# A change to a kernel

A Trainium2 kernel in Tile. Each change is traced through the code before it is run; then its result is given, and at the end why.

## The inputs

The reference program's inputs, by name, type and shape:

~~~text
x: float32 [6250, 160]
src: int32 [200000]
dst: int32 [200000]
edge_attr_10: float32 [200000, 10]
edge_attr_4: float32 [200000, 4]
edge_attr_64: float32 [200000, 64]
node_vec1: float32 [6250, 1]
node_vec1_n2: float32 [6250, 1]
node_vec1_n3: float32 [6250, 1]
L0_gnn_Ws_sc_a: float32 [64, 64]
L0_gnn_Wv_sc_a: float32 [32, 32]
L0_gnn_Ws_sc_c: float32 [64, 64]
L0_gnn_Wv_sc_c: float32 [32, 32]
L0_gnn_Ws_l1_a: float32 [64, 64]
L0_gnn_Wv_l1_a: float32 [32, 32]
L0_gnn_Ws_l1_c: float32 [64, 64]
L0_gnn_Wv_l1_c: float32 [32, 32]
L0_gnn_W_fc1: float32 [10, 100]
L0_gnn_W_fc2: float32 [100, 192]
L0_gnn_Ws_l2_a: float32 [96, 96]
L0_gnn_Wv_l2_a: float32 [96, 96]
L0_gnn_Ws_l2_c: float32 [96, 96]
L0_gnn_Wv_l2_c: float32 [96, 96]
L0_gnn_Ws_l3: float32 [96, 64]
L0_gnn_Wv_l3: float32 [96, 32]
L1_gnn_lin1_ws: float32 [64, 64]
L1_gnn_lin1_wv: float32 [32, 32]
L1_gnn_fc_w1: float32 [64, 64]
L1_gnn_fc_w2: float32 [64, 224]
L1_gnn_sc_ws: float32 [64, 96]
L1_gnn_sc_wv: float32 [32, 32]
L1_gnn_lin2_ws: float32 [96, 96]
L1_gnn_lin2_wv: float32 [128, 32]
~~~

## The kernel

This version passes the check below.

~~~python
import math
from contextlib import ExitStack
import concourse.bass as bass
import concourse.tile as tile
from concourse import mybir
from concourse.masks import make_identity
from concourse._compat import with_exitstack
F32 = mybir.dt.float32
I32 = mybir.dt.int32
AF = mybir.ActivationFunctionType
OP = mybir.AluOpType
AX = mybir.AxisListType
ET = mybir.EngineType
P = 128
N = 6250
E = 200000
S, V = 64, 32
D = S + 3 * V
NB = (N + P - 1) // P
NT = (E + P - 1) // P
W = 32
TMIN, TMAX = 3, 12
NP = NB * P + W
CH = 48
EC = 8
BG = 4
ZERO = 8
ROWS = P * NB + P
EPS = 1e-5
C_S = math.sin(math.pi / 8.0)
C_X = math.cos(math.pi / 8.0)
def plan():
    groups, t = [], 0
    while t < NT:
        n = TMAX
        while n > TMIN:
            u = (t + n) / NT
            if 8 * n * u + u * math.sqrt(P * n) / 4 <= W - 1.4:
                break
            n -= 1
        n = min(n, NT - t)
        groups.append((t, n))
        t += n
    return groups
GROUPS = plan()
NG = len(GROUPS)
def ready():
    after = []
    for b in range(NB - 1):
        u = math.sqrt(P * (b + 1) / N)
        e = E * u + 4.5 * math.sqrt(E * u * (1 - u)) + 64
        after.append(next((g for g, (t, _) in enumerate(GROUPS) if t * P >= e), NG))
    return after + [NG]
READY = ready()
def zeroed(g):
    b = ZERO + 4 + (GROUPS[g][0] + GROUPS[g][1] - 1) // 4
    return NP if b >= NB else b * P
def rows_of(b):
    return min(P, N - b * P)
def edges_of(t):
    return min(P, E - t * P)
@with_exitstack
def kernel_body(ctx: ExitStack, tc: tile.TileContext, a, out):
    nc = tc.nc
    const = ctx.enter_context(tc.tile_pool(name="const", bufs=1))
    prologue = ExitStack()
    pre = prologue.enter_context(tc.tile_pool(name="pre", bufs=1))
    work = prologue.enter_context(tc.tile_pool(name="first", bufs=2))
    psum = ctx.enter_context(tc.tile_pool(name="psum", bufs=2, space=bass.MemoryType.PSUM))
    dram = ctx.enter_context(tc.tile_pool(name="dram", bufs=1, space=bass.MemoryType.DRAM))
    pair = [psum.tile([P, 512], F32, name=f"pair{k}", bufs=1) for k in range(2)]
    tail_n, tail_e = N - (NB - 1) * P, E - (NT - 1) * P
    table = [dram.tile([N, D], F32, name=f"table{i}") for i in range(2)]
    xmid = dram.tile([N, D], F32, name="xmid")
    xself = dram.tile([N, 192], F32, name="xself")
    SLOTS = (448, 640)
    acc = [dram.tile([ROWS, SLOTS[i]], F32, name=f"acc{i}") for i in range(2)]
    sm = const.tile([P, 4, NP], F32, name="sm")
    sr = const.tile([P, NP], F32, name="sr")
    def zero(b):
        c = slice(b * P, b * P + P if b < NB - 1 else NP)
        nc.vector.memset(sm[:, :, c], 0.0)
        nc.vector.memset(sr[:, c], 0.0)
    pinned = [True]
    def matmul(*args, **kw):
        r = nc.tensor.matmul(*args, **kw)
        if pinned[0]:
            tc.keep_in_program_order(r)
    def transpose(*args):
        r = nc.tensor.transpose(*args)
        if pinned[0]:
            tc.keep_in_program_order(r)
    chunks = [range(b, min(b + BG, NB - 1)) for b in range(0, NB - 1, BG)] + [range(NB - 1, NB)]
    xs = []
    for bs in chunks:
        x = work.tile([P, BG, D], F32, name="xg", bufs=len(chunks))
        if bs[0] < NB - 1:
            nc.sync.dma_start(x, a["x_main"][:, bs[0]:bs[-1] + 1, :])
        else:
            nc.sync.dma_start(x[:tail_n, 0, :], a["x_tail"])
        xs.append(x)
    first = (const.tile([P, CH, 1], I32, name="src0"), const.tile([P, CH, 4], F32, name="ea0"))
    nc.sync.dma_start(first[0], a["src_main"][:, :CH, :])
    nc.sync.dma_start(first[1], a["ea_main"][:, :CH, :])
    def spread(t, s, v, n, q):
        nc.vector.memset(t, 0.0)
        q.dma_start(t[0:S, 0:n], a[s])
        for k in range(2):
            q.dma_start(t[S + k * V:S + k * V + V, n + k * V:n + k * V + V], a[v])
    l1 = pre.tile([P, 2, P], F32, name="l1")
    l1z = pre.tile([P, 2, V], F32, name="l1z")
    spread(l1[:, 0], "Ws_l1_a", "Wv_l1_a", S, nc.scalar)
    spread(l1[:, 1], "Ws_l1_c", "Wv_l1_c", S, nc.scalar)
    ident = const.tile([P, P], F32, name="ident")
    make_identity(nc, ident)
    for j, (k, q) in enumerate((("a", nc.scalar), ("c", nc.gpsimd))):
        for r in range(0, P, V):
            q.dma_start(l1z[r:r + V, j, :], a[f"Wv_l1_{k}"])
    nv = const.tile([P, NB, 3], F32, name="nv")
    nc.gpsimd.dma_start(nv[:, :NB - 1, :], a["nv_main"])
    nc.gpsimd.dma_start(nv[:tail_n, NB - 1, :], a["nv_tail"])
    fold = const.tile([P, W], F32, name="fold")
    nc.vector.tensor_reduce(fold, ident.rearrange("p (c w) -> p w c", w=W), AX.X, OP.add)
    rest = [const.tile([P, P], F32, name=f"rest{k}") for k in range(3)]
    for t in rest:
        nc.vector.memset(t, 0.0)
    iota = const.tile([P, W], F32, name="iota")
    nc.gpsimd.iota(iota, pattern=[[1, W]], base=0, channel_multiplier=0,
                   allow_small_or_imprecise_dtypes=True)
    d = a["dst"]
    base = const.tile([1, NG], I32, name="base")
    segments, g0 = [], 0
    while g0 < NG:
        g1 = g0
        while g1 < NG and GROUPS[g1][1] == GROUPS[g0][1]:
            g1 += 1
        segments.append((g0, g1))
        g0 = g1
    for g0, g1 in segments:
        t0, n = GROUPS[g0]
        nc.gpsimd.dma_start(base[:, g0:g1], bass.AP(tensor=d.tensor, offset=d.offset + t0 * P,
                                                    ap=[[0, 1], [n * P, g1 - g0]]))
    raw = pre.tile([P, NT], I32, name="raw")
    nc.gpsimd.memset(raw[:, NT - 1:], 0)
    nc.gpsimd.dma_start(raw[:, :NT - 1], a["dst_main"][:, :, 0])
    nc.gpsimd.dma_start(raw[:tail_e, NT - 1:], a["dst_tail"])
    fc1 = [const.tile([P, 100], F32, name="fc1_0"), const.tile([P, P], F32, name="fc1_1")]
    for t in fc1:
        nc.gpsimd.memset(t, 0.0)
    nc.gpsimd.dma_start(fc1[0][0:10], a["W_fc1"])
    fc2 = [const.tile([100, 192], F32, name="fc2_0"), const.tile([P, 224], F32, name="fc2_1")]
    for c0, at, n in ((64, 0, 64), (0, 64, 64), (128, 128, 64)):
        nc.gpsimd.dma_start(fc2[0][:, at:at + n], a["W_fc2"][:, c0:c0 + n])
    w23 = pre.tile([96, 480], F32, name="w23")
    at = 0
    for k, n in (("Ws_l2_a_t", 96), ("Ws_l2_c_t", 96), ("Ws_l3", S),
                 ("Wv_l2_a_t", 96), ("Wv_l2_c_t", 96), ("Wv_l3", V)):
        nc.gpsimd.dma_start(w23[:, at:at + n], a[k])
        at += n
    rm0 = const.tile([96, 4, 2, S + V], F32, name="rm0")
    rr0 = const.tile([64, 2, 2 * V], F32, name="rr0")
    rm1 = const.tile([P, 4, 192], F32, name="rm1")
    rr1 = const.tile([P, 192], F32, name="rr1")
    for t in (rm0, rr0, rm1, rr1):
        nc.gpsimd.memset(t, 0.0)
    limits = pre.tile([1, 2, NG], F32, name="limits")
    nc.gpsimd.memset(limits[:, 0], 0.0)
    for b, g in enumerate(READY):
        if g < NG:
            nc.gpsimd.memset(limits[:, 0, g:min(READY[b + 1], NG)], float(P * (b + 1)))
    g0 = 0
    while g0 < NG:
        g1 = g0
        while g1 < NG and zeroed(g1) == zeroed(g0):
            g1 += 1
        nc.gpsimd.memset(limits[:, 1, g0:g1], float(zeroed(g0) - W))
        g0 = g1
    eps = const.tile([P, 1], F32, name="eps")
    nc.gpsimd.memset(eps, EPS)
    def turn_nodes(bs, x):
        m, n = len(bs), rows_of(bs[0])
        p = psum.tile([P, 512], F32, name="pw", bufs=3)
        for j in range(m):
            transpose(p[:, j * P:j * P + n], x[:n, j, 0:P], ident[:n, :n])
        last = work.tile([P, BG * V], F32, name="xz")
        nc.vector.tensor_copy(last[:n, :m * V].rearrange("p (j d) -> p j d", d=V), x[:n, 0:m, P:D])
        z = pair[0][:, 0:P]
        transpose(z[:m * V, :n], last[:n, :m * V], ident[:n, :n])
        xt = work.tile([P, BG * P], F32, name="xt", bufs=2)
        zt = work.tile([P, P], F32, name="zt", bufs=2)
        w = (m - 1) * P + n
        if (bs[0] // BG) % 2:
            nc.scalar.activation(xt[:, :w], p[:, :w], AF.Copy)
        else:
            nc.vector.tensor_copy(xt[:, :w], p[:, :w])
        nc.scalar.activation(zt[:m * V, :n], z[:m * V, :n], AF.Copy)
        return xt, zt
    def send_nodes(bs, xt, zt):
        n = rows_of(bs[0])
        rows = work.tile([P, BG, D], F32, name="rg", bufs=2)
        qs = []
        for j in range(len(bs)):
            tag, k = (("pg", 2), ("pn", 1), ("pg", 2), (None, 0))[j]
            p = psum.tile([P, 512], F32, name=tag, bufs=k) if tag else pair[1]
            q = p[:n, :2 * D].rearrange("p (w d) -> p w d", w=2)
            matmul(q[:, :, 0:P], xt[:, j * P:j * P + n], l1, start=True, stop=True)
            qs.append(q)
        for j, q in enumerate(qs):
            v = slice(j * V, j * V + V)
            matmul(q[:, :, P:D], zt[v, :n], l1z[v], start=True, stop=True,
                   tile_position=(j * V, 0))
        for j, (b, q) in enumerate(zip(bs, qs)):
            t = rows[:n, j, :]
            nc.scalar.activation(t, q[:, 0, :], AF.Copy, scale=nv[:n, b, 0:1])
            nc.vector.scalar_tensor_tensor(t, q[:, 1, :], nv[:n, b, 1:2], t,
                                           op0=OP.mult, op1=OP.add)
        if n == P:
            nc.sync.dma_start(
                table[0][bs[0] * P:(bs[-1] + 1) * P, :].rearrange("(j p) d -> p j d", p=P),
                rows[:, :len(bs), :])
        else:
            nc.sync.dma_start(table[0][bs[0] * P:N, :], rows[:n, 0, :])
    ones = pre.tile([1, P], F32, name="ones")
    nc.vector.memset(ones, 1.0)
    off = const.tile([P, NT], F32, name="off")
    flag = const.tile([1, 1], I32, name="flag")
    over = pre.tile([P, 1], F32, name="over")
    tops = pre.tile([1, 2], F32, name="tops")
    def check():
        basef = pre.tile([1, NG], F32, name="basef")
        nc.vector.tensor_copy(basef, base)
        nc.vector.tensor_copy(off, raw)
        p = psum.tile([P, 512], F32, name="pw", bufs=3)
        matmul(p[:, :NG], ones, basef, start=True, stop=True)
        for g0, g1 in segments:
            t0, n = GROUPS[g0]
            m = g1 - g0
            o = off[:, t0:t0 + m * n].rearrange("p (g t) -> p g t", t=n)
            nc.vector.tensor_tensor(o, o, p[:, g0:g1, None].to_broadcast([P, m, n]), OP.subtract)
        nc.vector.memset(off[tail_e:, NT - 1:], 0.0)
        ends = pre.tile([P, 2], F32, name="ends")
        nc.vector.tensor_reduce(ends[:, 0:1], off, AX.X, OP.max)
        nc.vector.tensor_reduce(ends[:, 1:2], off, AX.X, OP.min)
        nc.vector.tensor_scalar(ends[:, 0:1], ends[:, 0:1], float(W - 1), None, op0=OP.subtract)
        nc.vector.scalar_tensor_tensor(over, ends[:, 1:2], -1.0, ends[:, 0:1],
                                       op0=OP.mult, op1=OP.max)
        nc.vector.tensor_tensor(limits[:, 0], limits[:, 0], basef, OP.subtract)
        nc.vector.tensor_tensor(limits[:, 1], basef, limits[:, 1], OP.subtract)
        nc.vector.tensor_reduce(tops[:, 1:2], limits, AX.XY, OP.max)
    def checked():
        p = pair[0]
        transpose(p[:1, :P], over, ident)
        nc.vector.tensor_reduce(tops[:, 0:1], p[:1, :P], AX.X, OP.max)
        top = pre.tile([1, 1], F32, name="top")
        nc.vector.tensor_reduce(top, tops, AX.X, OP.max)
        nc.vector.tensor_scalar(flag, top, 0.0, None, op0=OP.is_le)
    previous = None
    for c, (bs, x) in enumerate(zip(chunks, xs)):
        now = bs, turn_nodes(bs, x)
        if previous:
            send_nodes(previous[0], *previous[1])
        previous = now
        if c == 5:
            check()
    send_nodes(previous[0], *previous[1])
    checked()
    r2, r3 = 1.0 / math.sqrt(2.0), 1.0 / math.sqrt(3.0)
    nc.vector.tensor_scalar(fc2[0][:, 160:], fc2[0][:, 160:], r3, None, op0=OP.mult)
    for b in range(ZERO):
        zero(b)
    wsc = [const.tile([P, 2, P], F32, name="wsc"), const.tile([V, 2, V], F32, name="wscz")]
    for j, k in enumerate("ac"):
        spread(wsc[0][:, j], f"Ws_sc_{k}", f"Wv_sc_{k}", S, nc.sync)
        nc.sync.dma_start(wsc[1][:, j], a[f"Wv_sc_{k}"])
    who = [const.tile([P, 288], F32, name="who"), const.tile([V, 2 * V], F32, name="whoz")]
    spread(who[0][:, 0:P], "lin1_ws", "lin1_wv", S, nc.sync)
    spread(who[0][:, P:], "sc_ws", "sc_wv", 96, nc.sync)
    nc.sync.dma_start(who[1][:, 0:V], a["lin1_wv"])
    nc.sync.dma_start(who[1][:, V:], a["sc_wv"])
    r32 = 1.0 / math.sqrt(32.0)
    for o, f in ((who[0][:S], 0.125), (who[0][S:], r32), (who[1], r32)):
        nc.vector.tensor_scalar(o, o, f, None, op0=OP.mult)
    own = const.tile([P, NB, 2], F32, name="own")
    gets = const.tile([P, NB, 2], F32, name="gets")
    half = const.tile([P, NB, 1], F32, name="half")
    for n, bs in ((P, slice(0, NB - 1)), (tail_n, slice(NB - 1, NB))):
        nc.vector.tensor_scalar(own[:n, bs], nv[:n, bs, 0:2], C_S, None, op0=OP.mult)
        nc.vector.tensor_scalar(half[:n, bs], nv[:n, bs, 0:1], 0.5, None, op0=OP.mult)
        m = bs.stop - bs.start
        nc.vector.scalar_tensor_tensor(
            gets[:n, bs], nv[:n, bs, 0:2], C_X / 4.0, nv[:n, bs, 2:3].to_broadcast([n, m, 2]),
            op0=OP.mult, op1=OP.mult)
    p = psum.tile([P, 512], F32, name="pw", bufs=3)
    q = p[:96, :192].rearrange("p (j d) -> p j d", j=2)
    for j in range(2):
        for o, w, m in ((q[:, j, 0:S], w23[:, j * 96:j * 96 + 96], w23[:, 192:256]),
                        (q[:, j, S:], w23[:, 256 + j * 96:352 + j * 96], w23[:, 448:480])):
            matmul(o, w, m, start=True, stop=True)
        for k in range(2):
            matmul(p[k * V:k * V + V, 192 + j * V:224 + j * V],
                   w23[:, 320 + j * 96:352 + j * 96], w23[:, 448:480], start=True, stop=True,
                   tile_position=(0, k * V))
    nc.vector.tensor_copy(rm0[0:64, 0, :, 0:S], q[0:64, :, 0:S])
    nc.vector.tensor_copy(rm0[64:96, 0, :, S:], q[64:96, :, S:])
    for c, at_c, at_d in ((1, (32, 64), 0), (2, (0, 64), 32), (3, (0, 32), 64)):
        for k, r in enumerate(at_c):
            nc.vector.tensor_copy(rm0[r:r + 32, c, :, S:], q[32 * k:32 * k + 32, :, S:])
        nc.vector.tensor_copy(rm0[at_d:at_d + 32, c, :, 0:S], q[64:96, :, 0:S])
    for k in range(2):
        nc.vector.tensor_copy(
            rr0[k * V:k * V + V, :, k * V:k * V + V],
            p[k * V:k * V + V, 192:256].rearrange("p (j d) -> p j d", j=2))
    nc.sync.dma_start(fc1[0][64:74], a["W_fc1"])
    nc.sync.dma_start(fc1[1][:64, :64], a["fc_w1"])
    nc.sync.dma_start(fc1[1][64:, 64:], a["fc_w1"])
    for r in (0, 64):
        for c0, at, n in ((64, 0, 64), (0, 64, 64), (128, 128, 96)):
            nc.sync.dma_start(fc2[1][r:r + 64, at:at + n], a["fc_w2"][:, c0:c0 + n])
    for at, n, f in ((0, 160, 0.125), (160, 32, r3 / 8), (192, 32, r2 / 8)):
        nc.vector.tensor_scalar(fc2[1][:, at:at + n], fc2[1][:, at:at + n], f, None, op0=OP.mult)
    vx, vy, vz = (slice(96 + c * V, 96 + (c + 1) * V) for c in range(3))
    ss = slice(0, 96)
    l2s, l2v = a["lin2_ws"], a["lin2_wv"]
    A0, A1, C0, C1, B, Dd, F = (l2s[0:32], l2s[32:64], l2v[0:32], l2v[32:64], l2v[64:96], l2s[64:96],
                                l2v[96:128])
    rows = (((B, vx), (A0, ss), (B, vy), (A1, ss), (B, vz)),
            ((C0, vx), (F, vz), (C1, vx), (Dd, ss), (F, vy)),
            ((F, vz), (C0, vy), (C1, vy), (F, vx), (Dd, ss)),
            ((F, vy), (Dd, ss), (C0, vz), (F, vx), (C1, vz)))
    pieces = []
    for c, parts in enumerate(rows):
        pieces += [(rm1[32 * k:32 * k + 32, c, v], w) for k, (w, v) in enumerate(parts[:4])]
        pieces.append((rr1[32 * c:32 * c + 32, parts[4][1]], parts[4][0]))
    for o, i in pieces:
        nc.sync.dma_start(o, i)
    fs, fv = 0.25 / math.sqrt(96.0), 0.25 / math.sqrt(128.0)
    for o, f in ((rm1[:, :, 0:96], fs), (rm1[:, :, 96:], fv), (rr1[:, 0:96], fs),
                 (rr1[:, 96:], fv), (rm1[32:64, 1, vz], -1.0), (rm1[96:128, 2, vx], -1.0),
                 (rm1[0:32, 3, vy], -1.0)):
        nc.vector.tensor_scalar(o, o, f, None, op0=OP.mult)
    prologue.close()
    def turned(x, work, tag, bufs):
        n = x.shape[0]
        p = psum.tile([P, 512], F32, name=tag, bufs=bufs)
        transpose(p[:, 0:n], x[:, 0:P], ident[:n, :n])
        transpose(p[:V, P:P + n], x[:, P:D], ident[:n, :n])
        xt = work.tile([P, 2, P], F32, name="xt")
        nc.scalar.activation(xt[:, 0, :n], p[:, 0:n], AF.Copy)
        nc.scalar.activation(xt[:V, 1, :n], p[:V, P:P + n], AF.Copy)
        return xt
    def mixed(xt, n, w, tag, bufs):
        p = psum.tile([P, 512], F32, name=tag, bufs=bufs)
        q = p[:n, :2 * D].rearrange("p (w d) -> p w d", w=2)
        matmul(q[:, :, 0:P], xt[:, 0, :n], w[0], start=True, stop=True)
        matmul(q[:, :, P:D], xt[:V, 1, :n], w[1], start=True, stop=True)
        return q
    def normed(y, mv):
        n = y.shape[0]
        nc.vector.bn_stats(mv[:n, 2:8], y)
        nc.vector.bn_aggr(mv[:n, 0:2], mv[:n, 2:8])
        nc.scalar.activation(mv[:n, 1:2], mv[:n, 1:2], AF.Sqrt, bias=eps[:n])
        nc.vector.reciprocal(mv[:n, 1:2], mv[:n, 1:2])
        nc.vector.tensor_scalar(y, y, mv[:n, 0:1], mv[:n, 1:2], op0=OP.subtract, op1=OP.mult)
    def second_nodes(b, work, clear):
        n = rows_of(b)
        rows = slice(b * P, b * P + n)
        st = {}
        def fetch():
            x = st["x"] = work.tile([P, D], F32, name="nx", bufs=5)
            nc.sync.dma_start(x[:n], a["x_main"][:, b, :] if b < NB - 1 else a["x_tail"])
        def self_part():
            st["xs"] = turned(st["x"][:n], work, "pn", 1)
        def self_mix():
            x = st["x"]
            q = mixed(st["xs"], n, wsc, "pn", 1)
            for k in range(2):
                nc.vector.scalar_tensor_tensor(x[:n], q[:, k, :], own[:n, b, k:k + 1], x[:n],
                                               op0=OP.mult, op1=OP.add)
        def summed():
            p = psum.tile([P, 512], F32, name="pn", bufs=1)
            q = p[:n, :2 * D].rearrange("p (w d) -> p w d", w=2)
            for c in range(4):
                l = sm[:96, c, rows]
                if c < 2:
                    matmul(q[:, :, 0:S + V], l, rm0[:, c], start=(c == 0), stop=False)
                else:
                    v = S + (c - 1) * V
                    matmul(q[:, :, 0:S], l, rm0[:, c, :, 0:S], start=False, stop=False)
                    matmul(q[:, :, v:v + V], l, rm0[:, c, :, S:], start=False, stop=False)
            matmul(q[:, :, S + V:D], sr[:64, rows], rr0, start=False, stop=True)
            y = st["x"][:n]
            for k in range(2):
                nc.vector.scalar_tensor_tensor(y, q[:, k, :], gets[:n, b, k:k + 1], y,
                                               op0=OP.mult, op1=OP.add)
            mv = work.tile([P, 8], F32, name="mv")
            normed(y, mv)
        def turn():
            st["xt"] = turned(st["x"][:n], work, "pn", 1)
        def mix():
            xt = st["xt"]
            p = psum.tile([P, 512], F32, name="pn", bufs=1)
            matmul(p[:n, 0:P], xt[:, 0, :n], who[0][:, :P], start=True, stop=True)
            matmul(p[:n, D:D + D], xt[:, 0, :n], who[0][:, P:], start=True, stop=True)
            matmul(p[:n, P:D], xt[:V, 1, :n], who[1][:, :V], start=True, stop=True)
            matmul(p[:n, 2 * D:2 * D + V], xt[:V, 1, :n], who[1][:, V:], start=True, stop=True)
            r = work.tile([P, D], F32, name="nr")
            nc.scalar.activation(r[:n], p[:n, 0:D], AF.Copy, scale=nv[:n, b, 0:1])
            nc.scalar.dma_start(table[1][rows, :], r[:n])
            o = work.tile([P, 192], F32, name="no", bufs=3)
            nc.scalar.activation(o[:n], p[:n, D:D + 192], AF.Copy)
            nc.scalar.dma_start(xself[rows, :], o[:n])
            nc.scalar.dma_start(xmid[rows, :], st["x"][:n])
            if clear:
                nc.vector.memset(sm[:, :, b * P:b * P + P], 0.0)
                nc.vector.memset(sr[:, b * P:b * P + P], 0.0)
        return [fetch, self_part, self_mix], [summed, turn, mix]
    def last_nodes(b, work, clear):
        n = rows_of(b)
        rows = slice(b * P, b * P + n)
        st = {}
        def fetch():
            x = st["x"] = work.tile([P, D], F32, name="nx", bufs=5)
            o = st["o"] = work.tile([P, 192], F32, name="no", bufs=3)
            nc.sync.dma_start(x[:n], xmid[rows, :])
            nc.sync.dma_start(o[:n], xself[rows, :])
        def summed():
            x, o = st["x"][:n], st["o"][:n]
            p = psum.tile([P, 512], F32, name="pn", bufs=1)
            q = p[:n, :192]
            matmul(q, sr[:, rows], rr1, start=True, stop=False)
            matmul(q[:, 0:160], sm[:, 0, rows], rm1[:, 0, 0:160], start=False, stop=False)
            for c in (1, 2, 3):
                v = slice(96 if c == 2 else 0, 192)
                matmul(q[:, v], sm[:, c, rows], rm1[:, c, v], start=False, stop=(c == 3))
            nc.vector.tensor_tensor(o, q, o, OP.add)
            f = nv[:n, b, 0:1]
            y = work.tile([P, D], F32, name="nr")
            nc.scalar.activation(y[:n, 0:S], o[:, 0:S], AF.Silu, scale=f)
            gate = work.tile([P, V], F32, name="gate")
            nc.scalar.activation(gate[:n], o[:, S:96], AF.Tanh, scale=half[:n, b])
            nc.vector.tensor_scalar(gate[:n], gate[:n], 1.0, half[:n, b], op0=OP.add, op1=OP.mult)
            nc.vector.tensor_tensor(
                y[:n, S:D].rearrange("p (c d) -> p c d", c=3),
                o[:, 96:192].rearrange("p (c d) -> p c d", c=3),
                gate[:n, None, :].to_broadcast([n, 3, V]), OP.mult)
            nc.vector.tensor_tensor(x, y[:n], x, OP.add)
            mv = work.tile([P, 8], F32, name="mv")
            normed(x, mv)
            nc.scalar.dma_start(out[rows, :], x)
        return [fetch], [summed]
    def windows(i, loads, work, inputs_of):
        nw = (192, 224)[i]
        scalar = lambda w, place: (w, V, 0, 2, place, 2)
        vector = lambda w, place, step, c=0, n=3: (w, 0, S + c * V, n, place, step)
        kinds = ((scalar(0, 2), scalar(S, 5), vector(128, 9, 2), vector(160, 0, 3)),
                 (scalar(0, 2), scalar(S, 10), vector(128, 9, 2), vector(160, 5, 3, 0, 2),
                  vector(160, 1, 1, 2, 1), vector(192, 0, 3)))[i]
        sums = (((5, 2, 5), (0, 2, 3), (2, 1, 3), (2, 2, 3)),
                ((9, 1, 5), (2, 1, 5), (0, 2, 5), (0, 1, 5)))[i]
        made = {}
        def scalars(c):
            t0, t1 = c * CH, min((c + 1) * CH, NT)
            m = min(t1, NT - 1) - t0
            if c == 0:
                s, e = first
            else:
                s = loads.tile([P, CH, 1], I32, name="src")
                e = loads.tile([P, CH, 4], F32, name="ea")
                nc.sync.dma_start(s[:, :m], a["src_main"][:, t0:t0 + m, :])
                nc.sync.dma_start(e[:, :m], a["ea_main"][:, t0:t0 + m, :])
            if t1 == NT:
                nc.sync.dma_start(s[:tail_e, m, :], a["src_tail"])
                nc.sync.dma_start(e[:tail_e, m, :], a["ea_tail"])
            made["c", c] = (s, e)
        def of(t):
            if ("c", t // CH) not in made:
                scalars(t // CH)
            s, e = made["c", t // CH]
            k, n = t % CH, edges_of(t)
            return s[:n, k, :], off[:n, t:t + 1], e[:n, k, :]
        def inputs(c):
            e0 = c * EC * P
            n = min(EC * P, E - e0)
            k, of_e = ((10, a["e10"]), (64, a["e64"]))[i]
            e = inputs_of[c % 3]
            for h in range(2):
                if i == 0 and n == EC * P:
                    nc.sync.dma_start(
                        e[h * 64:h * 64 + k].rearrange("p (u m) -> p u m", m=2 * P),
                        of_e[:, e0:e0 + n].rearrange("p (u h m) -> p u h m", h=2, m=2 * P)[:, :, h])
                    continue
                for u in range(0, n, 4 * P):
                    r = u + h * 2 * P
                    m = min(2 * P, n - r)
                    if m > 0:
                        nc.sync.dma_start(e[h * 64:h * 64 + k, u // 2:u // 2 + m],
                                          of_e[:, e0 + r:e0 + r + m])
            made["e", c] = e
        def hidden(u):
            t0 = 4 * u
            c = t0 // EC
            for k in (c, c + 1):
                if ("e", k) not in made and k * EC < NT:
                    inputs(k)
            e = made["e", c]
            n = min(4 * P, E - t0 * P)
            h = work.tile([P, 512], F32, name="h", bufs=2)
            at = (t0 % EC) * P // 2
            m = min(n, 2 * P)
            if i == 0:
                halves = [(0, m)] + [(1, n - m)] * (n > m)
                for j, m in halves:
                    k = slice(64 * j, 64 * j + 64)
                    matmul(pair[j][:100, :m], fc1[0][k], e[k, at:at + m], start=True, stop=True)
                for j, m in halves:
                    nc.scalar.activation(h[:100, 2 * P * j:2 * P * j + m], pair[j][:100, :m], AF.Silu)
            else:
                p = pair[u % 2]
                k = P if n > 2 * P else 64
                if n == 4 * P or n <= 2 * P:
                    parts = ((k, 0, m),)
                else:
                    parts = ((P, 0, n - 2 * P), (64, n - 2 * P, 2 * P))
                for kk, c0, c1 in parts:
                    matmul(p[:kk, c0:c1], fc1[1][:kk, :kk], e[:kk, at + c0:at + c1],
                           start=True, stop=True)
                    nc.scalar.activation(h[:kk, c0:c1], p[:kk, c0:c1], AF.Silu, scale=0.125)
            made["h", u] = h
        def weights(ps):
            for p in ps:
                pw = psum.tile([P, 512], F32, name="pw", bufs=3)
                made["w", p] = pw.rearrange("p (j d) -> p j d", j=2)
            for p, j in [(p, j) for p in ps for j in range(2)] if i == 0 else \
                    [(p, j) for j in range(2) for p in ps]:
                t = 2 * p + j
                if t < NT:
                    h, n = made["h", p // 2], edges_of(t)
                    if i == 0:
                        l, r = h[:100, (t % 4) * P:(t % 4) * P + n], fc2[0]
                    else:
                        k = slice(64 * (p % 2), 64 * (p % 2) + 64)
                        l, r = h[k, j * P:j * P + n], fc2[1][k]
                    matmul(made["w", p][:n, j, :nw], l, r, start=True, stop=True)
        def gather(p):
            g = work.tile([P, 2, D], F32, name="g", bufs=8)
            for j in range(2):
                t = 2 * p + j
                if t < NT:
                    n = edges_of(t)
                    nc.gpsimd.indirect_dma_start(
                        out=g[:n, j, :], out_offset=None, in_=table[i][:, :],
                        in_offset=bass.IndirectOffsetOnAxis(ap=of(t)[0], axis=0))
            made["g", p] = g
        def products(p):
            m = min(2, NT - 2 * p)
            n = P if m == 2 else edges_of(2 * p)
            mid = work.tile([P, 2, 14 * V], F32, name="mid", bufs=6)
            q, g = made["w", p], made["g", p]
            def parts(x, at, step, k):
                u = x[:, :, at:at + V]
                return bass.AP(tensor=u.tensor, offset=u.offset,
                               ap=[u.ap[0], u.ap[1], [step, k], [1, V]])
            for w, w_step, c, k, place, step in kinds:
                nc.vector.tensor_tensor(
                    parts(mid[:n, :m], V * place, V * step, k), parts(g[:n, :m], c, V, k),
                    parts(q[:n, :m], w, w_step, k), OP.mult)
            made["m", p] = mid
        def places(p):
            s = work.tile([P, 2, 4, W], F32, name="sel", bufs=6)
            for j in range(2):
                t = 2 * p + j
                if t < NT:
                    n = edges_of(t)
                    _, w, e = of(t)
                    made["last"] = nc.vector.scalar_tensor_tensor(
                        s[:n, j], iota[:n, None, :].to_broadcast([n, 4, W]), w,
                        e[:, :, None].to_broadcast([n, 4, W]), op0=OP.is_equal, op1=OP.mult)
            made["s", p] = s
        group_of = {}
        for g, (t0, m) in enumerate(GROUPS):
            for t in range(t0, t0 + m):
                group_of[t] = (g, t == t0, t == t0 + m - 1)
        def aggregate(t):
            g, first, last = group_of[t]
            if first:
                made["p", g] = psum.tile([P, 512], F32, name="pg", bufs=2)
            pg = made["p", g]
            n = edges_of(t)
            s, mid = made["s", t // 2], made["m", t // 2]
            for c, (at, step, k) in enumerate(sums):
                o = mid[:n, t % 2, V * at:V * at + V]
                o = bass.AP(tensor=o.tensor, offset=o.offset, ap=[o.ap[0], [V * step, k], [1, V]])
                matmul(pg[32 * c:32 * c + 32, :k * V], s[:n, t % 2, c, :], o,
                       start=first, stop=last, tile_position=(0, 32 * c))
            if last:
                r = work.tile([P, 160], F32, name="r")
                w = (96, P)[i]
                nc.scalar.activation(r[:, :w], pg[:, :w], AF.Copy)
                if i == 0:
                    nc.scalar.activation(r[:32, 96:], pg[:32, 96:160], AF.Copy)
                else:
                    for c in range(4):
                        k = slice(32 * c, 32 * c + 32)
                        nc.scalar.activation(rest[g % 3][k, k], pg[k, P:P + V], AF.Copy)
                made["r", g] = r
        def turn(g):
            r = made["r", g]
            pt = pair[g % 2][:, 2 * P:]
            if i == 0:
                transpose(pt[:96, :P], r[:, :96], ident)
                transpose(pt[:64, P:P + W], r[:32, 96:160], ident[:32, :32])
            else:
                transpose(pt[:, :P], r[:, :P], ident)
                matmul(pt[:, P:P + W], rest[g % 3], fold, start=True, stop=True)
            with tc.issue_after(made["last"].ins):
                b = nc.vector.value_load(base[0:1, g:g + 1], min_val=0, max_val=NP - W)
            at = bass.ds(b, W)
            h, k = ((96, 64), (P, P))[i]
            nc.vector.tensor_tensor(
                sm[:h, :, at], pt[:h, :P].rearrange("p (c w) -> p c w", c=4), sm[:h, :, at], OP.add)
            made["last"] = nc.vector.tensor_tensor(sr[:k, at], pt[:k, P:P + W], sr[:k, at], OP.add)
        units = (NT + 3) // 4
        pairs_of = lambda u: [p for p in (2 * u, 2 * u + 1) if 2 * p < NT]
        waiting, turned_to = [], 0
        nodes, left = (second_nodes, last_nodes)[i], list(range(NB))
        prepared, coming, going = [], [], []
        def prepare():
            if not coming and left and len(prepared) < 3:
                b = left.pop(0)
                first_, then = nodes(b, work, i == 0)
                first_.pop(0)()
                coming.extend(first_)
                coming.append((b, then))
            elif len(coming) > 1:
                coming.pop(0)()
            if len(coming) == 1:
                prepared.append(coming.pop())
        def proceed(ends):
            if not going and prepared and READY[prepared[0][0]] <= ends:
                going.extend(prepared.pop(0)[1])
            if going:
                going.pop(0)()
            return going or prepared
        for u in range(-4, units + 1):
            before = turned_to
            if i == 0 and ZERO + 4 + u < NB:
                zero(ZERO + 4 + u)
            if u + 4 < units:
                for p in pairs_of(u + 4):
                    gather(p)
            if 0 <= u + 2 < units:
                weights(pairs_of(u + 2))
            if 0 <= u + 3 < units:
                hidden(u + 3)
            if 0 <= u + 2 < units:
                for p in pairs_of(u + 2):
                    places(p)
                    products(p)
            if u >= 0:
                ended, waiting = waiting, []
                for t in range(4 * u, min(4 * u + 4, NT)):
                    if t == 4 * u + 2:
                        prepare()
                    aggregate(t)
                    if group_of[t][2]:
                        waiting.append(group_of[t][0])
                for g in ended:
                    turn(g)
                    turned_to = g + 1
                proceed(turned_to if u + 3 > units else before)
        for g in waiting:
            turn(g)
        while coming or left:
            prepare()
        while proceed(NG):
            pass
    def general(i, loads, work):
        slots = SLOTS[i]
        parts, hid = ((10, 100), (64, 64))[i]
        nw = (192, 224)[i]
        zeros = work.tile([P, 704], F32, name="zeros", bufs=1)
        nc.gpsimd.memset(zeros, 0.0)
        rows = acc[i].rearrange("(p r) d -> p r d", p=P)
        for r in range(ROWS // P):
            nc.sync.dma_start(rows[:, r, :], zeros[:, :slots])
        pos = work.tile([P, 1], F32, name="pos", bufs=1)
        nc.gpsimd.iota(pos, pattern=[[0, 1]], base=0, channel_multiplier=1,
                       allow_small_or_imprecise_dtypes=True)
        trash = work.tile([P, 1], F32, name="trash", bufs=1)
        nc.vector.tensor_scalar(trash, pos, float(N), None, op0=OP.add)
        before = work.tile([P, P], F32, name="before", bufs=1)
        nc.gpsimd.iota(before, pattern=[[1, P]], base=0, channel_multiplier=0,
                       allow_small_or_imprecise_dtypes=True)
        nc.vector.tensor_scalar(before, before, pos, None, op0=OP.is_lt)
        def body(t, n):
            at = bass.ds(t, 1) if n == P else None
            e = loads.tile([P, EC * P], F32, name="e", bufs=2)
            es = bass.ds(t * P, n) if n == P else slice(E - n, E)
            nc.sync.dma_start(e[:parts, :n], a[("e10", "e64")[i]][:, es])
            s = loads.tile([P, CH, 1], I32, name="src")
            ea = loads.tile([P, CH, 4], F32, name="ea")
            ds_ = loads.tile([P, CH], I32, name="raw")
            for o, nm in ((s[:n, 0, :], "src"), (ea[:n, 0, :], "ea"), (ds_[:n, 0:1], "dst")):
                if n == P:
                    v = a[nm + "_main"][:, at, :].rearrange("p o d -> p (o d)")
                else:
                    v = a[nm + "_tail"]
                nc.sync.dma_start(o, v)
            dstf = work.tile([P, 1], F32, name="dstf")
            nc.vector.tensor_copy(dstf[:n], ds_[:n, 0:1])
            g = work.tile([P, 2, D], F32, name="g", bufs=8)
            g = g[:n, 0, :]
            nc.gpsimd.indirect_dma_start(
                out=g, out_offset=None, in_=table[i][:, :],
                in_offset=bass.IndirectOffsetOnAxis(ap=s[:n, 0, :], axis=0))
            ph = psum.tile([P, 512], F32, name="pn", bufs=1)
            nc.tensor.matmul(ph[:hid, :n], fc1[i][:parts, :hid], e[:parts, :n],
                             start=True, stop=True)
            h = work.tile([P, 512], F32, name="h", bufs=3)
            nc.scalar.activation(h[:hid, :n], ph[:hid, :n], AF.Silu, scale=(1.0, 0.125)[i])
            pw = psum.tile([P, 512], F32, name="pw", bufs=3)
            nc.tensor.matmul(pw[:n, :nw], h[:hid, :n], fc2[i][:hid, :nw], start=True, stop=True)
            pr = psum.tile([P, 512], F32, name="pn", bufs=1)
            nc.tensor.matmul(pr[:n, :n], dstf[:n].to_broadcast([n, n]), ident[:n, :n],
                             start=True, stop=True)
            eq = work.tile([P, P], F32, name="eq", bufs=1)
            nc.vector.tensor_scalar(eq[:n, :n], pr[:n, :n], dstf[:n], None, op0=OP.is_equal)
            dup = work.tile([P, P], F32, name="dup", bufs=1)
            nc.vector.tensor_tensor(dup[:n, :n], eq[:n, :n], before[:n, :n], OP.mult)
            some = work.tile([P, 1], F32, name="some")
            nc.vector.tensor_reduce(some[:n], dup[:n, :n], AX.X, OP.max)
            to = work.tile([P, 1], I32, name="to")
            nc.vector.scalar_tensor_tensor(to[:n], some[:n], trash[:n], dstf[:n],
                                           op0=OP.mult, op1=OP.max)
            mid = work.tile([P, 704], F32, name="zeros2", bufs=1)
            A, C = [(64, V), (96, V)], [(0, V), (32, V)]
            B, Dd, F = (128, V), (160, V), (192, V)
            gs = [(0, V), (32, V)]
            gx = [(S + c * V, V) for c in range(3)]
            a0, a1 = ((A[k], gs[k], 0) for k in range(2))
            bx, by, bz = ((B, gx[c], 0) for c in range(3))
            c0, c1 = ([(C[k], gs[k], c) for c in range(4)] for k in range(2))
            dx, dy, dz = ((Dd, gx[c], 1 + c) for c in range(3))
            f = lambda v, c: (F, gx[v], c)
            if i == 0:
                put = [a0, a1, bx, dx, c0[1], c1[1], c0[2], dy, c1[2], c0[3], c1[3], dz, by, bz]
            else:
                put = [bx, a0, by, a1, c0[1], f(1, 1), c1[1], dx, f(0, 2), c0[2], c1[2], f(2, 2),
                       f(0, 3), dz, c0[3], f(1, 3), bz, f(2, 1), dy, c1[3]]
            c0 = 0
            for (w0, m), (g0, _), c in put:
                nc.vector.scalar_tensor_tensor(
                    mid[:n, c0:c0 + m], pw[:n, w0:w0 + m], ea[:n, 0, c:c + 1], g[:, g0:g0 + m],
                    op0=OP.mult, op1=OP.mult)
                c0 += m
            assert c0 == slots, (c0, slots)
            rows_ = work.tile([P, 704], F32, name="zeros", bufs=1)
            for h0 in range(0, slots, 352):
                w = min(352, slots - h0)
                pm = psum.tile([P, 512], F32, name="pg", bufs=2)
                nc.tensor.matmul(pm[:n, :w], eq[:n, :n], mid[:n, h0:h0 + w], start=True, stop=True)
                nc.scalar.activation(rows_[:n, h0:h0 + w], pm[:n, :w], AF.Copy)
            nc.gpsimd.indirect_dma_start(
                out=acc[i][:, :], out_offset=bass.IndirectOffsetOnAxis(ap=to[:n], axis=0),
                in_=rows_[:n, :slots], in_offset=None, compute_op=OP.add)
        with tc.For_i(0, NT - 1, 1) as t:
            body(t, P)
        body(NT - 1, tail_e)
        h = (96, P)[i]
        into = [(h * k, h, lambda c, k=k: sm[:h, k, c]) for k in range(4)]
        into.append((4 * h, slots - 4 * h, lambda c: sr[:slots - 4 * h, c]))
        for b in range(NB):
            n = rows_of(b)
            r = work.tile([P, 704], F32, name="zeros", bufs=1)
            nc.sync.dma_start(r[:n, :slots], acc[i][b * P:b * P + n, :])
            for c0, m, to in into:
                p = psum.tile([P, 512], F32, name="pg", bufs=2)
                nc.tensor.transpose(p[:m, :n], r[:n, c0:c0 + m], ident[:n, :n])
                nc.vector.tensor_copy(to(slice(b * P, b * P + n)), p[:m, :n])
    ok = nc.values_load(flag[0:1, 0:1], min_val=0, max_val=1)
    with tc.If(ok > 0) as cmp:
        with tc.tile_pool(name="loads", bufs=2) as loads, \
                tc.tile_pool(name="edges", bufs=2) as work:
            inputs_of = [loads.tile([P, EC * P // 2], F32, name=f"e{k}", bufs=1) for k in range(3)]
            for e in inputs_of:
                nc.vector.memset(e, 0.0)
            for i in range(2):
                windows(i, loads, work, inputs_of)
    with cmp.Else():
        pinned[0] = False
        for i in range(2):
            with tc.tile_pool(name=f"loads{i}", bufs=2) as loads, \
                    tc.tile_pool(name=f"edges{i}", bufs=2) as work:
                general(i, loads, work)
                for b in range(NB):
                    for steps in (second_nodes, last_nodes)[i](b, work, False):
                        for step in steps:
                            step()
def _blocks(name, v):
    import numpy as _np
    v = v.reshape(v.shape[0], -1)
    full = v.shape[0] // P
    main = v[:full * P].reshape(full, P, v.shape[1]).transpose(1, 0, 2)
    return {name + "_main": _np.ascontiguousarray(main),
            name + "_tail": _np.ascontiguousarray(v[full * P:])}
def kernel(**inputs):
    import numpy as _np
    import concourse.bacc as _bacc
    import concourse.tile as _tile
    from concourse import mybir as _mybir
    from concourse.bass_utils import run_bass_kernel_spmd as _run
    i = {k: _np.asarray(v) for k, v in inputs.items()}
    x = i["x"]
    vec = x[:, S:].reshape(N, V, 3).transpose(0, 2, 1).reshape(N, 3 * V)
    nv = _np.concatenate([i["node_vec1"], i["node_vec1_n2"], i["node_vec1_n3"]], axis=1)
    arrays = {
        **_blocks("x", _np.concatenate([x[:, :S], vec], axis=1)), **_blocks("nv", nv),
        **_blocks("src", i["src"]), **_blocks("dst", i["dst"]), **_blocks("ea", i["edge_attr_4"]),
        "dst": i["dst"], "e10": i["edge_attr_10"].T, "e64": i["edge_attr_64"].T,
    }
    for k, v in i.items():
        if k.startswith(("L0_gnn_", "L1_gnn_")):
            name = k[len("L0_gnn_"):]
            arrays.update({name + "_t": v.T} if "_l2_" in name else {name: v})
    arrays = {f"in_{k}": _np.ascontiguousarray(v) for k, v in arrays.items()}
    nc = _bacc.Bacc("TRN2", target_bir_lowering=False, num_devices=1)
    args = {k[3:]: nc.dram_tensor(k, v.shape, _mybir.dt.from_np(v.dtype), kind="ExternalInput").ap()
            for k, v in arrays.items()}
    out = nc.dram_tensor("out_0", (N, D), F32, kind="ExternalOutput").ap()
    with _tile.TileContext(nc) as tc:
        kernel_body(tc, args, out)
    r = _run(nc, [arrays], core_ids=[0])
    got = r.results[0]["out_0"]
    vec = got[:, S:].reshape(N, 3, V).transpose(0, 2, 1).reshape(N, 3 * V)
    return _np.ascontiguousarray(_np.concatenate([got[:, :S], vec], axis=1))
~~~

## The check

Each version is built for the chip and then run in the instruction-level simulator with its race detector on. The run must end, and the outputs must be finite and agree with the reference within bounds. A version can fail by a data race, a semaphore race, a deadlock, NaN or inf, wrong values, a read of memory that it has not written, or a refusal by the build. The simulator fills memory that was never written with NaN and refuses most reads of bytes that still belong to an earlier tile. Tile gives a tile its slot at its first write; tiles of one tag take their slots in the order in which the code first writes them, while other ready work may be reordered; a deadlock over slots is found when the kernel is built.

## Change 1, to the kernel above

~~~diff
--- before.py
+++ after.py
@@ -72,7 +72,7 @@
     tail_n, tail_e = N - (NB - 1) * P, E - (NT - 1) * P
     table = [dram.tile([N, D], F32, name=f"table{i}") for i in range(2)]
     xmid = dram.tile([N, D], F32, name="xmid")
-    xself = dram.tile([N, 192], F32, name="xself")
+    xown = dram.tile([N, D], F32, name="xown")
     SLOTS = (448, 640)
     acc = [dram.tile([ROWS, SLOTS[i]], F32, name=f"acc{i}") for i in range(2)]
     sm = const.tile([P, 4, NP], F32, name="sm")
@@ -361,13 +361,25 @@
         nc.scalar.activation(mv[:n, 1:2], mv[:n, 1:2], AF.Sqrt, bias=eps[:n])
         nc.vector.reciprocal(mv[:n, 1:2], mv[:n, 1:2])
         nc.vector.tensor_scalar(y, y, mv[:n, 0:1], mv[:n, 1:2], op0=OP.subtract, op1=OP.mult)
-    def second_nodes(b, work, clear):
+    owned = set()
+    def own_nodes(b, work):
+        n = rows_of(b)
+        rows = slice(b * P, b * P + n)
+        (fetch, self_part, self_mix), _ = second_nodes(b, work, False, "ne")
+        def store():
+            nc.scalar.dma_start(xown[rows, :], self_mix()[:n])
+            owned.add(b)
+        return [fetch, self_part, store]
+    def second_nodes(b, work, clear, name="nx"):
         n = rows_of(b)
         rows = slice(b * P, b * P + n)
         st = {}
         def fetch():
-            x = st["x"] = work.tile([P, D], F32, name="nx", bufs=5)
-            nc.sync.dma_start(x[:n], a["x_main"][:, b, :] if b < NB - 1 else a["x_tail"])
+            x = st["x"] = work.tile([P, D], F32, name=name, bufs=4 if name == "nx" else 1)
+            if b in owned:
+                nc.sync.dma_start(x[:n], xown[rows, :])
+            else:
+                nc.sync.dma_start(x[:n], a["x_main"][:, b, :] if b < NB - 1 else a["x_tail"])
         def self_part():
             st["xs"] = turned(st["x"][:n], work, "pn", 1)
         def self_mix():
@@ -376,6 +388,7 @@
             for k in range(2):
                 nc.vector.scalar_tensor_tensor(x[:n], q[:, k, :], own[:n, b, k:k + 1], x[:n],
                                                op0=OP.mult, op1=OP.add)
+            return x
         def summed():
             p = psum.tile([P, 512], F32, name="pn", bufs=1)
             q = p[:n, :2 * D].rearrange("p (w d) -> p w d", w=2)
@@ -400,29 +413,31 @@
             xt = st["xt"]
             p = psum.tile([P, 512], F32, name="pn", bufs=1)
             matmul(p[:n, 0:P], xt[:, 0, :n], who[0][:, :P], start=True, stop=True)
-            matmul(p[:n, D:D + D], xt[:, 0, :n], who[0][:, P:], start=True, stop=True)
             matmul(p[:n, P:D], xt[:V, 1, :n], who[1][:, :V], start=True, stop=True)
-            matmul(p[:n, 2 * D:2 * D + V], xt[:V, 1, :n], who[1][:, V:], start=True, stop=True)
             r = work.tile([P, D], F32, name="nr")
             nc.scalar.activation(r[:n], p[:n, 0:D], AF.Copy, scale=nv[:n, b, 0:1])
             nc.scalar.dma_start(table[1][rows, :], r[:n])
-            o = work.tile([P, 192], F32, name="no", bufs=3)
-            nc.scalar.activation(o[:n], p[:n, D:D + 192], AF.Copy)
-            nc.scalar.dma_start(xself[rows, :], o[:n])
             nc.scalar.dma_start(xmid[rows, :], st["x"][:n])
             if clear:
                 nc.vector.memset(sm[:, :, b * P:b * P + P], 0.0)
                 nc.vector.memset(sr[:, b * P:b * P + P], 0.0)
-        return [fetch, self_part, self_mix], [summed, turn, mix]
+        return [fetch] + [self_part, self_mix] * (b not in owned), [summed, turn, mix]
     def last_nodes(b, work, clear):
         n = rows_of(b)
         rows = slice(b * P, b * P + n)
         st = {}
         def fetch():
-            x = st["x"] = work.tile([P, D], F32, name="nx", bufs=5)
-            o = st["o"] = work.tile([P, 192], F32, name="no", bufs=3)
+            x = st["x"] = work.tile([P, D], F32, name="nx", bufs=4)
             nc.sync.dma_start(x[:n], xmid[rows, :])
-            nc.sync.dma_start(o[:n], xself[rows, :])
+        def self_part():
+            st["xs"] = turned(st["x"][:n], work, "pn", 1)
+        def self_mix():
+            xt = st["xs"]
+            p = psum.tile([P, 512], F32, name="pn", bufs=1)
+            matmul(p[:n, 0:160], xt[:, 0, :n], who[0][:, P:], start=True, stop=True)
+            matmul(p[:n, 160:192], xt[:V, 1, :n], who[1][:, V:], start=True, stop=True)
+            o = st["o"] = work.tile([P, 192], F32, name="no", bufs=4)
+            nc.scalar.activation(o[:n], p[:n, 0:192], AF.Copy)
         def summed():
             x, o = st["x"][:n], st["o"][:n]
             p = psum.tile([P, 512], F32, name="pn", bufs=1)
@@ -447,7 +462,7 @@
             mv = work.tile([P, 8], F32, name="mv")
             normed(x, mv)
             nc.scalar.dma_start(out[rows, :], x)
-        return [fetch], [summed]
+        return [fetch, self_part, self_mix], [summed]
     def windows(i, loads, work, inputs_of):
         nw = (192, 224)[i]
         scalar = lambda w, place: (w, V, 0, 2, place, 2)
@@ -624,15 +639,22 @@
         waiting, turned_to = [], 0
         nodes, left = (second_nodes, last_nodes)[i], list(range(NB))
         prepared, coming, going = [], [], []
+        later, early = list(range(NB // 2, NB)) if i == 0 else [], []
         def prepare():
-            if not coming and left and len(prepared) < 3:
+            if not coming and left and len(prepared) < 2:
                 b = left.pop(0)
+                if b in later:
+                    later.remove(b)
                 first_, then = nodes(b, work, i == 0)
                 first_.pop(0)()
                 coming.extend(first_)
                 coming.append((b, then))
             elif len(coming) > 1:
                 coming.pop(0)()
+            elif early or later:
+                if not early:
+                    early.extend(own_nodes(later.pop(0), work))
+                early.pop(0)()
             if len(coming) == 1:
                 prepared.append(coming.pop())
         def proceed(ends):
~~~

### Trace

1. Hunks in order.
 - DRAM `xself` [N,192] becomes `xown` [N,D].
 - `own_nodes` and the set `owned` are new. `second_nodes` takes a tag name: "nx" has 4 slots, "ne" has 1. Its `fetch` may read `xown`, and `self_mix` returns x.
 - `mix` loses two matmuls, the "no" tile and the `xself` store. The returned list shortens when b is in `owned`.
 - `last_nodes` gets `self_part` and `self_mix`, using PSUM tag "pn", tag "xt", and "no" with 4 slots.
 - `prepare` stops at 2 prepared blocks and gains an `early`/`later` branch.

2. Do the moved matmuls give the same numbers? The old code put `who[0][:, P:]` (288-128 = 160 columns) at 160..319 and the z part at 320..351, then copied 192 columns. The new code writes 0:160 and 160:192 and copies 0:192. Each matmul starts and stops alone on disjoint columns, so the bit clearing that the Trainium skill (PSUM page) gives for a first matmul costs nothing. The input is `xmid`, the same normalised x that `turn` turned for `mix`. The values agree, and the copy from PSUM by ScalarE is legal.

3. Is `xown` written before it is read? `fetch` reads it only if `b in owned`, and `owned.add(b)` follows the store in trace order. `nodes(b, ...)` and its first step run in the same call, so list and source agree. A block popped from `left` while its early work is pending is simply loaded from `x_main`. In the If branch this closes.

4. The Else branch is traced after the If branch, with `owned` still filled. There `second_nodes` would read `xown` rows that only the If branch stores. That is a real fault when `flag` is 0. `READY` and `plan()` are fitted to the expected destination distribution, so such a run need not occur in the check.

5. Can `while coming or left: prepare()` spin with two blocks prepared and one left? READY for block 46: u = sqrt(6016/6250) = 0.9811, e ≈ 196559, tile 1535.6. Groups are 3 tiles long there, so the last needed group ends by tile 1537, in unit 384. It is turned at 385, and block 46 is taken by 386. Block 48 is then fetched at 387, and `left` is empty before the last prepare at u=390. No spin.

6. Slots of "nx": at most 2 prepared or coming, plus 1 going, is 3 of 4. "ne" is held by one early chain at a time, and its next fetch waits for a store written earlier. Both close.

7. Slots of "xt": `turned` takes `work.tile([P, 2, P], F32, name="xt")` with no bufs, from pool "edges" with bufs=2. The tile lives from `turned` to the matmuls one step later. Three kinds of step now hold one across steps: a coming block (`self_part` to `self_mix`), a going block (`turn` to `mix`), and an early block (`self_part` to `store`). Can all three hold one at once?

8. First trips, i=0. `prepare` runs once per unit from u=0.
 - u=0,1,2: fetch, self_part, self_mix of block 0, after which it is prepared.
 - u=3,4,5: block 1. `prepared` is now 2.
 - u=6: `coming` is empty and `len(prepared) < 2` is false, so the `early` branch runs. NB=49, `later` = 24..48, and `own_nodes(24)` fetches.
 - u=7: its self_part. u=8: its store.
 - In general u=6+3k fetches, 7+3k turns, 8+3k stores, for block 24+k. All 25 blocks would last until u=80.

9. When is block 0 taken? u = sqrt(128/6250) = 0.14311, E·u = 28622, deviation 156.6, so e ≈ 28622+705+64 = 29390, tile 229.6. Groups: 8·12+sqrt(1536)/4 = 105.8, and 105.8·u ≤ 30.6 holds up to t+n = 452, so groups are 12 tiles here. The first start at or above 229.6 is 240, giving READY[0] = 20. Group 19 (tiles 228..239) ends in unit 59 and is turned at u=60. `proceed(before)` sees 20 at u=61 and pops block 0 there.

10. The early phase at u=61: 61-6 = 55 = 3·18+1. So `prepare` at u=61 runs the self_part of `own_nodes(42)`. `early` is left as `[store]`, and 42 holds "xt" slot A.

11. Following the trace from there:
 - u=61, proceed: `summed` of block 0. `prepared` is [1].
 - u=62, prepare: `coming` is empty and `prepared` is 1, so block 2 is fetched (not owned, full list). The early store is not run. proceed: `turn` of block 0 fills "xt" slot B.
 - u=63, prepare: `self_part` of block 2. Its transposes write the single "pn" bank, then `nc.scalar.activation(xt[:, 0, :n], ...)` needs a third "xt" slot. proceed: `mix` of block 0.
 - u=64: `self_mix` of block 2. u=65: `store` of block 42.

12. Can a slot come free by reordering? B is freed by `mix`'s matmuls into a "pn" tile with `bufs=1`. Tiles of one tag are first written in code order, so that tile comes after the one of block 2's `self_part`. That earlier tile is released only when its activations have read it, and they wait for an "xt" slot. A is freed by 42's `mixed`, whose "pn" tile comes later still. `matmul` and `transpose` are also pinned by `keep_in_program_order` while `pinned[0]` is true. So the activation waits for a matmul that waits for the activation's own bank: a cycle.

13. Did the earlier version meet this? There only coming and going tiles overlapped: self_part at pop+2 beside a turn at pop+1, two tiles for two slots. The early chain adds the third holder, and the `prepare` order lets it stall between its steps.

14. Weighing: the "xt" cycle arises from fixed Python order in the If branch, independent of data and of engine timing, and is found over slots while building. The stale `owned` in the Else branch would show only at run time and only on other inputs, so it ranks second. The forecast is a deadlock over the two "xt" slots and the single "pn" bank, around unit 63 of the first layer.

Verdict before the run: it deadlocks (chance of passing: 4 in 100).

### Result

The version deadlocked.

~~~text
DeadlockException: Deadlock detected!
Tile src_6553 (needed by I-6555, InstDMACopy from kernel.py::484) is waiting for a slot of tag 'src' (without tag= or offset=, a tile's tag is its name) of pool 'loads' (bufs=2); all of that tag's slots are held by src_4875, src_5729.
Tile ea_6554 (needed by I-6556, InstDMACopy from kernel.py::485) is waiting for a slot of tag 'ea' (without tag= or offset=, a tile's tag is its name) of pool 'loads' (bufs=2); all of that tag's slots are held by ea_4876, ea_5730.
Tile ne_5640 (needed by I-5641, InstDMACopy from kernel.py::382) is waiting for a slot of tag 'ne' (without tag= or offset=, a tile's tag is its name) of pool 'edges' (bufs=1); all of that tag's slots are held by ne_5200.
Tile xt_5427 (needed by I-5428, InstActivation from kernel.py::348) is waiting for a slot of tag 'xt' (without tag= or offset=, a tile's tag is its name) of pool 'edges' (bufs=2); all of that tag's slots are held by xt_5277, xt_5369.
Tile nx_9036 (needed by I-9037, InstDMACopy from kernel.py::382) is waiting for a slot of tag 'nx' (without tag= or offset=, a tile's tag is its name) of pool 'edges' (bufs=4); all of that tag's slots are held by nx_1221, nx_5353, nx_6827, nx_8027.
Tile pn_5451 (needed by I-5452, InstMatmult from kernel.py::86) is waiting for a slot of tag 'pn' (without tag= or offset=, a tile's tag is its name) of pool 'psum' (bufs=1); all of that tag's slots are held by pn_5424.
Tile g_5590 (needed by I-5593, InstDMACopy from kernel.py::565) is waiting for a slot of tag 'g' (without tag= or offset=, a tile's tag is its name) of pool 'edges' (bufs=8); all of that tag's slots are held by g_5304, g_5311, g_5372, g_5379, g_5460, g_5467, g_5522, g_5529.
Tile sel_5549 (needed by I-5550, InstTensorScalarPtr from kernel.py::590) is waiting for a slot of tag 'sel' (without tag= or offset=, a tile's tag is its name) of pool 'edges' (bufs=6); all of that tag's slots are held by sel_5329, sel_5337, sel_5399, sel_5407, sel_5485, sel_5493.
[cut]
~~~

## Trying a fix

Steps 11 and 12 found this: xt_5427 waits behind xt_5277 and xt_5369, and pn_5451 behind pn_5424. `prepare` must finish an early chain before fetching a block, leaving two "xt" holders; a third slot costs 1024 bytes. Step 4's stale `owned` is cleared too.

~~~diff
--- before.py
+++ after.py
@@ -642,5 +642,5 @@
         later, early = list(range(NB // 2, NB)) if i == 0 else [], []
         def prepare():
-            if not coming and left and len(prepared) < 2:
+            if not coming and not early and left and len(prepared) < 2:
                 b = left.pop(0)
                 if b in later:
@@ -811,4 +811,5 @@
     with cmp.Else():
         pinned[0] = False
+        owned.clear()
         for i in range(2):
             with tc.tile_pool(name=f"loads{i}", bufs=2) as loads, \
~~~

An early chain starts only with `coming` empty and now ends before the next fetch, so early or coming holds one "xt" tile and going the other. A fetch slips by at most two units, while blocks 0 and 1 are taken some twenty units apart. The early work ends near unit 90, so the final loop cannot spin. SBUF is unchanged by the patch, with roughly 212448 of about 212,800 bytes used. Chance of passing: 86 in 100.

The patched version passed the check.

The run confirms that with `not early` in the test of `prepare` the version builds and passes; the patched version was not run on a chip. The patch cures the fault for the check and gives up only the overlap of an early chain with a coming block, whose fetch may slip by up to two units. `owned.clear()` was not tested alone and is not proven, nor is the byte total. Counted on from step 10, block 42 ends at unit 62, block 2 takes units 63 to 65, and the last six early chains take 66 to 83, so the early work ends at unit 83 and not near 90. Running a whole early chain in one call of `prepare` is another place; it was not tried.

## Why change 1 failed

The deciding rule, that tiles of one tag are first written in code order, is in the statement of the check: with the single "pn" bank it forbids the later matmuls that would free an "xt" slot from passing the copy that needs one. Before the change a block's steps ran in consecutive calls of `prepare` once it was fetched, so at most one coming and one going block shared the two slots. A started `early` chain, served last, had no such protection.

On a chip. The build stops while the instructions are being ordered, so no program exists and nothing reaches a chip.

The trace in hindsight. The forecast was right, by the right cause; steps 8 to 12 decided it. The `ne_5640` wait does not contradict step 6: `ne_5200` is likely held because its chain is caught in the cycle. Step 4's stale `owned` in the Else branch has no run that shows it. The code supports it, and the patched version removes it with `owned.clear()`. The remark that the check need not take that branch was a guess about the inputs.

To carry over. When a step-by-step helper is interleaved with existing ones, count how many chains can hold a tile of a shared tag between two of their steps, and see whether the release needs a slot of another tag, here the single PSUM bank, that comes later in code order. Look especially at a started chain that the dispatcher serves last.
